# A change to a kernel

A Trainium2 kernel in Tile for eight cores. Each change is traced through the code before it is run; then its result is given, and at the end why.

## The inputs

From the reference program:

~~~python
kernel_name = 'mk_conv_preact_d2_conv_nhwc64_r2_232b6f'
~~~

The reference program's inputs, by name, type and shape, before any split over the cores:

~~~text
x: bfloat16 [8, 128, 128, 32]
L0_conv_w15: bfloat16 [5, 5, 96, 32]
L0_conv_b15: bfloat16 [32]
L0_conv_w25: bfloat16 [5, 5, 32, 32]
L0_conv_b25: bfloat16 [32]
L0_conv_w13: bfloat16 [3, 3, 96, 32]
L0_conv_b13: bfloat16 [32]
L0_conv_w23: bfloat16 [3, 3, 32, 32]
L0_conv_b23: bfloat16 [32]
L0_conv_w12: bfloat16 [2, 2, 96, 32]
L0_conv_b12: bfloat16 [32]
L0_conv_w22: bfloat16 [2, 2, 32, 32]
L0_conv_b22: bfloat16 [32]
L0_conv_wd1: bfloat16 [3, 3, 32, 32]
L0_conv_bd1: bfloat16 [32]
L0_conv_wd2: bfloat16 [3, 3, 32, 32]
L0_conv_bd2: bfloat16 [32]
L0_conv_wd3: bfloat16 [3, 3, 32, 32]
L0_conv_bd3: bfloat16 [32]
L0_conv_wca: bfloat16 [1, 1, 32, 96]
L0_conv_bca: bfloat16 [96]
L0_conv_wcb: bfloat16 [3, 3, 128, 32]
L0_conv_bcb: bfloat16 [32]
L0_conv_bn_gamma: bfloat16 [32]
L0_conv_bn_beta: bfloat16 [32]
L0_conv_bn_mean: bfloat16 [32]
L0_conv_bn_var: bfloat16 [32]
L0_conv_whf: bfloat16 [1, 1, 96, 32]
L0_conv_bhf: bfloat16 [32]
L1_conv_codebook: bfloat16 [512, 32]
~~~

## The kernel

This version passes the check below.

~~~python
import numpy as np
import concourse.bass as bass
import concourse.tile as tile
from concourse import mybir
AF = mybir.ActivationFunctionType
ALU = mybir.AluOpType
AX = mybir.AxisListType
F32 = mybir.dt.float32
F16 = mybir.dt.float16
BF16 = mybir.dt.bfloat16
I32 = mybir.dt.int32
U32 = mybir.dt.uint32
U16 = mybir.dt.uint16
def input_shard_spec():
    return {"x": (("core_a", "core_b", "hbm"), None, None, None)}
LAYOUT16 = {}
LAYOUT32 = {}
def _consts():
    p = np.arange(128)
    c = p % 32
    b = p // 32
    eye32 = (c[:, None] == c[None, :]).astype(np.float32)
    parts16 = []
    def add16(name, a):
        a = np.asarray(a, np.float32).reshape(128, -1)
        off = sum(q.shape[1] for q in parts16)
        LAYOUT16[name] = (off, a.shape[1])
        parts16.append(a)
    vl = np.zeros((128, 64))
    vh = np.zeros((128, 64))
    for h2 in range(64):
        vl[2 * h2, h2] = vl[2 * h2 + 1, h2] = 0.5
        vh[2 * h2, h2], vh[2 * h2 + 1, h2] = -0.5, 0.5
    add16("VL", vl)
    add16("VH", vh)
    add16("ID", np.eye(128))
    sgn = np.array([[1, -1, -1, 1], [1, -1, 1, -1], [1, 1, -1, -1], [1, 1, 1, 1]], np.float32)
    m1 = np.zeros((128, 128))
    for pb in range(4):
        for pos in range(4):
            for ch in range(32):
                m1[32 * pb + ch, 32 * pos + ch] = 0.5 * sgn[pos, pb]
    add16("M1", m1)
    m3 = np.zeros((128, 4, 128))
    for g in range(4):
        for pos in range(4):
            for ch in range(32):
                m3[32 * g + ch, g, 32 * pos + ch] = 0.5
    add16("M3", m3)
    sel = np.zeros((128, 2, 64))
    for pos in range(4):
        i, j = pos // 2, pos % 2
        for ch in range(32):
            sel[32 * pos + ch, i, 32 * j + ch] = 1
    add16("SEL", sel)
    ca = np.zeros((128, 128))
    ca[p % 32 == 0] = 1
    ca[p % 32 == 1] = 4096
    add16("CA", ca)
    add16("CB", np.full((128, 128), 128.0))
    add16("CC", np.full((128, 128), 1.0 / 32.0))
    add16("RB", np.full((128, 512), -3072.0))
    add16("RC", np.tile(np.where(np.arange(512) < 256, np.arange(512) / 512.0, 0.5), (128, 1)))
    k16 = np.concatenate(parts16, 1).astype(np.float16)
    parts32 = []
    def add32(name, a):
        a = np.asarray(a, np.float32).reshape(128, -1)
        off = sum(q.shape[1] for q in parts32)
        LAYOUT32[name] = (off, a.shape[1])
        parts32.append(a)
    add32("A", 0.25 * eye32)
    add32("B", 0.5 * eye32 * (b[:, None] == 0))
    add32("ONES", np.ones((128, 128)))
    add32("NHALF", np.full((128, 128), -0.5))
    add32("eps3", np.full((128, 1), 1e-3))
    add32("pm5", np.full((128, 1), -0.5))
    add32("pp5", np.full((128, 1), 0.5))
    add32("nm2", np.where(b == 0, -2.0, 0.0))
    add32("mhl", np.where(b >= 2, 1.0, 0.0))
    add32("slh", np.where(b < 2, -0.5, 0.5))
    add32("mh", np.where(c == 0, 1.0, 0.0))
    add32("mB", np.where(c == 1, 3072.0, 0.0))
    k32 = np.concatenate(parts32, 1).astype(np.float32)
    return k16, k32
def kernel(tc, ins, outs):
    nc = tc.nc
    PSUM = bass.MemoryType.PSUM
    k16, k32 = _consts()
    d16 = nc.inline_tensor(k16)
    d32 = nc.inline_tensor(k32)
    V, S, G, T = nc.vector, nc.scalar, nc.gpsimd, nc.tensor
    I = {k.replace("L0_conv_", "").replace("L1_conv_", ""): v for k, v in ins.items()}
    mm = T.matmul
    pools = []
    def pool(name, **kw):
        cm = tc.tile_pool(name=name, **kw)
        p = cm.__enter__()
        pools.append(cm)
        return p
    sp = pool("sb", bufs=1)
    dp = pool("db", bufs=2)
    def sb(name, shape, dt):
        return sp.tile(shape, dt, name=name)
    xs = sp.tile([128, 4096], BF16, tag="big0", name="xs")
    xv = I["x"][0].rearrange("h w c -> h (w c)")
    c16 = sb("c16", list(k16.shape), F16)
    c32 = sb("c32", list(k32.shape), F32)
    def K16(n):
        o, l = LAYOUT16[n]
        return c16[:, o:o + l]
    def K32(n):
        o, l = LAYOUT32[n]
        return c32[:, o:o + l]
    TB = {5: 0, 3: 25, 2: 34}
    w1r = sb("w1r", [128, 38, 32], BF16)
    vec = sb("vec", [16, 128], BF16)
    w2 = sb("w2", [128, 38, 32], BF16)
    wd = sb("wd", [128, 27, 32], BF16)
    wca = sb("wca", [128, 128], BF16)
    wcb = sb("wcb", [128, 9, 32], BF16)
    whf = sb("whf", [128, 32], BF16)
    cbn = sb("cbn", [128, 4, 32], BF16)
    V.memset(vec[:], 40.0)
    V.memset(w1r[0:32], 0.0)
    V.memset(wca[:, 0:32], 0.0)
    V.memset(whf[0:32], 0.0)
    nc.sync.dma_start(xs[:, 0:1024], xv[:, 0:1024])
    nc.scalar.dma_start(c16[:, :256], d16[:, :256])
    nc.scalar.dma_start(xs[:, 1024:2048], xv[:, 1024:2048])
    nc.sync.dma_start(xs[:, 2048:3072], xv[:, 2048:3072])
    nc.scalar.dma_start(xs[:, 3072:4096], xv[:, 3072:4096])
    nc.sync.dma_start(c32[:], d32[:])
    for k in (5, 3, 2):
        nc.scalar.dma_start(w1r[32:128, TB[k]:TB[k] + k * k, :], I["w1%d" % k].rearrange("a b i o -> i (a b) o"))
    names = ["b15", "b13", "b12", "b25", "b23", "b22", "bd1", "bd2", "bd3", "bcb", "bn_gamma", "bn_beta", "bn_mean", "bn_var", "bhf"]
    for r, n in enumerate(names):
        nc.sync.dma_start(vec[r:r + 1, :].rearrange("p (q c) -> p q c", q=4), I[n][:].unsqueeze(0).broadcast_to([4, 32]).unsqueeze(0))
    nc.sync.dma_start(vec[15:16, 32:128], I["bca"][:].unsqueeze(0))
    nc.sync.dma_start(cbn[:], I["codebook"].rearrange("(k p) c -> p k c", p=128))
    for k in (5, 3, 2):
        for q in range(4):
            nc.sync.dma_start(w2[32 * q:32 * q + 32, TB[k]:TB[k] + k * k, :], I["w2%d" % k].rearrange("a b i o -> i (a b) o"))
    nc.sync.dma_start(c16[:, 256:], d16[:, 256:])
    for l in range(3):
        for q in range(4):
            nc.sync.dma_start(wd[32 * q:32 * q + 32, 9 * l:9 * l + 9, :], I["wd%d" % (l + 1)].rearrange("a b i o -> i (a b) o"))
    for q in range(4):
        nc.sync.dma_start(wca[32 * q:32 * q + 32, 32:128], I["wca"][0, 0])
    nc.sync.dma_start(wcb[:], I["wcb"].rearrange("a b i o -> i (a b) o"))
    nc.sync.dma_start(whf[32:128], I["whf"][0, 0])
    def border(eng, t, p):
        R, C = t.shape[-2], t.shape[-1]
        eng.memset(t[:, 0:p, :], 0.0)
        eng.memset(t[:, R - p:R, :], 0.0)
        eng.memset(t[:, p:R - p, 0:p], 0.0)
        eng.memset(t[:, p:R - p, C - p:C], 0.0)
    H = sb("H", [128, 68, 68], F16)
    border(G, H, 2)
    Y = {k: sb("Y%d" % k, [128, 20, 68], F16) for k in (5, 3, 2)}
    for k in (5, 3, 2):
        border(G, Y[k], 2)
    D1 = sb("D1", [128, 8, 4, 68], F16)
    D2 = sb("D2", [128, 20, 68], F16)
    D3 = sb("D3", [128, 8, 4, 68], F16)
    border(G, D2, 2)
    for t in (D1, D3):
        G.memset(t[:, 0:2], 0.0)
        G.memset(t[:, 6:8], 0.0)
        G.memset(t[:, :, :, 0:2], 0.0)
        G.memset(t[:, :, :, 66:68], 0.0)
    P = sb("P", [128, 66, 66], F16)
    border(G, P, 1)
    def powr(out, a, e):
        G.tensor_tensor(out, a, K32("pm5" if e < 0 else "pp5"), op=ALU.pow)
    lh = sp.tile([128, 64, 2, 32], F16, tag="big1", name="lh")
    xp = xs[:].rearrange("h (w j c) -> h w j c", j=2, c=32)
    for q in range(4):
        sl = slice(16 * q, 16 * q + 16)
        V.tensor_tensor(lh[:, sl, 0, :], xp[:, sl, 0, :], xp[:, sl, 1, :], op=ALU.add)
        V.tensor_tensor(lh[:, sl, 1, :], xp[:, sl, 1, :], xp[:, sl, 0, :], op=ALU.subtract)
    st = sb("st", [128, 8, 6], F32)
    vt = sb("vt", [128, 16], F32)
    with tc.tile_pool(name="ps1", bufs=1, space=PSUM) as pp:
        for q in range(8):
            ps = pp.tile([128, 512], F32, tag="dw", bufs=5, name="dw")
            for w in range(8):
                w2i = 8 * q + w
                for bd in range(4):
                    mm(ps[32 * bd:32 * bd + 32, 64 * w:64 * w + 64], lh[:, w2i, bd // 2, :], K16("VH" if bd % 2 else "VL"),
                       start=(w == 0), stop=(w == 7), skip_group_check=True)
            S.activation(H[:, 2:66, 2 + 8 * q:10 + 8 * q].rearrange("p h w -> p w h"), ps[:].rearrange("p (w h) -> p w h", w=8), AF.Identity)
            V.bn_stats(st[:, q, :], ps[:])
        mv = sb("mv", [128, 2], F32)
        V.bn_aggr(mv[:], st[:])
        ex = sb("ex", [128, 1], F32)
        V.scalar_tensor_tensor(ex[:], mv[:, 0:1], mv[:, 0:1], mv[:, 1:2], op0=ALU.mult, op1=ALU.add)
        pst = pp.tile([128, 2], F32, tag="sm", bufs=2, name="pst")
        mm(pst[:, 0:1], K32("A"), ex[:], start=True, stop=True, skip_group_check=True)
        mm(pst[:, 1:2], K32("B"), mv[:, 0:1], start=True, stop=True, skip_group_check=True)
        sm = sb("sm", [128, 2], F32)
        V.tensor_copy(sm[:], pst[:])
        vv = sb("vv", [128, 1], F32)
        V.scalar_tensor_tensor(vv[:], sm[:, 1:2], sm[:, 1:2], sm[:, 0:1], op0=ALU.mult, op1=ALU.subtract)
        V.tensor_scalar(vv[:], vv[:], -1.0, 1e-5, op0=ALU.mult, op1=ALU.add)
        rs = sb("rs", [128, 1], F32)
        powr(rs[:], vv[:], -0.5)
        w1 = sb("w1", [128, 38, 32], F16)
        V.tensor_scalar(w1[:, 0:25], w1r[:, 0:25], rs[:], None, op0=ALU.mult)
        V.tensor_scalar(w1[:, 25:38], w1r[:, 25:38], rs[:], None, op0=ALU.mult)
    def lrelu(dst, u):
        V.scalar_tensor_tensor(dst, u, 0.3, u, op0=ALU.mult, op1=ALU.max)
    hs = sb("hs", [128, 1], F32)
    hfn = sp.tile([128, 64, 64], F16, tag="big2", name="hfn")
    dg = sb("dg", [128, 1], F32)
    M1s = sb("M1s", [128, 128], F16)
    M2 = sb("M2", [128, 4, 32], F16)
    bhp = sb("bhp", [128, 1], F32)
    bds = sb("bds", [128, 3], F32)
    sg = sb("sg", [128, 2], F32)
    vb = sb("vb", [128, 1], F32)
    def small():
        V.tensor_scalar(hs[:], sm[:, 1:2], K32("nm2"), rs[:], op0=ALU.mult, op1=ALU.mult)
        G.tensor_scalar(hfn[:], H[:, 2:66, 2:66], rs[:], hs[:], op0=ALU.mult, op1=ALU.add)
        V.tensor_scalar(dg[:], K32("mhl"), rs[:], 1.0, op0=ALU.mult, op1=ALU.add)
        V.tensor_scalar(M1s[:], K16("M1"), dg[:], None, op0=ALU.mult)
        for q in range(4):
            V.tensor_scalar(M2[:, q, :], whf[:], -0.5 if q < 2 else 0.5, None, op0=ALU.mult)
        V.tensor_scalar(bhp[:], vt[:, 14:15], K32("slh"), None, op0=ALU.mult)
        for l, e in enumerate((3, 5, 7)):
            V.tensor_scalar(bds[:, l:l + 1], vt[:, 6 + l:7 + l], 2.0 ** -e, None, op0=ALU.mult)
        V.tensor_tensor(vb[:], vt[:, 13:14], K32("eps3"), op=ALU.add)
        powr(vb[:], vb[:], -0.5)
        V.tensor_tensor(sg[:, 0:1], vb[:], vt[:, 10:11], op=ALU.mult)
        V.tensor_tensor(sg[:, 1:2], vt[:, 9:10], vt[:, 12:13], op=ALU.subtract)
        V.tensor_scalar(sg[:, 1:2], sg[:, 1:2], sg[:, 0:1], vt[:, 11:12], op0=ALU.mult, op1=ALU.add)
    cbT = sb("cbT", [128, 512], F32)
    cbq = sb("cbq", [128, 512], F32)
    tab = sb("tab", [128, 1536, 2], BF16)
    cmx = sb("cmx", [128, 2], F32)
    cm = sb("cm", [128, 1], F32)
    def codebook(pp):
        cbr = sb("cbr", [128, 4, 4, 32], BF16)
        for q in range(4):
            V.tensor_copy(cbr[:, :, q, :], cbn[:])
        cbe = sb("cbe", [128, 4, 2, 8, 16], BF16)
        for q in range(8):
            G.tensor_copy(cbe[:, :, :, q, :], cbn[:].rearrange("p k (q e) -> p k e q", e=2))
        zc = pp.tile([128, 4, 512], F32, tag="z", bufs=1, name="zc")
        pc = zc[:, 0]
        for k in range(4):
            mm(pc[:, 128 * k:128 * k + 128], cbr[:, k].rearrange("p q c -> p (q c)"), K16("ID"), start=(k == 0), stop=(k == 3), skip_group_check=True)
        V.tensor_copy(cbT[:], pc)
        V.tensor_tensor(cbq[:], cbT[:], cbT[:], op=ALU.mult)
        V.tensor_tensor(cbT[:, 256:], cbT[:, 256:], cbT[:, :256], op=ALU.subtract)
        G.memset(tab[:, 0:512], 0.0)
        G.memset(tab[:, 1024:1536], 0.0)
        for e in range(2):
            pt = zc[:, 1 + e]
            for k in range(4):
                mm(pt[:, 128 * k:128 * k + 128], cbe[:, k, e].rearrange("p q c -> p (q c)"), K16("ID"), start=(k == 0), stop=(k == 3), skip_group_check=True)
            S.activation(tab[:, 512:1024, e], pt, AF.Identity)
        pn = zc[:, 3]
        mm(pn, K32("NHALF")[0:32, :], cbq[0:32, :], start=True, stop=True)
        V.tensor_reduce(cmx[:, 0:1], pn, axis=AX.X, op=ALU.min)
        V.tensor_scalar(cmx[:, 0:1], cmx[:, 0:1], -1.0, 1e-30, op0=ALU.mult, op1=ALU.add)
        V.tensor_scalar(cmx[:, 1:2], cmx[:, 0:1], 2.0, None, op0=ALU.mult)
        powr(cm[:], cmx[:, 1:2], 0.5)
        V.tensor_tensor(cbq[:, 256:], cbq[:, 256:], cbq[:, :256], op=ALU.subtract)
    xf = sp.tile([128, 4, 64, 16], F16, tag="big0", name="xf")
    xg = sp.tile([128, 64, 64], F16, tag="big1", name="xg")
    st2 = sb("st2", [128, 8, 6], F32)
    am16 = sb("am16", [128, 512], F16)
    with tc.tile_pool(name="ps2", bufs=1, space=PSUM, reuse_waits="tile") as pp:
        for bi, k in enumerate((5, 3, 2)):
            ps = pp.tile([128, 2, 512], F32, tag="c1", bufs=2, name="c1")
            o = {5: 2, 3: 1, 2: 0}[k]
            for h in range(2):
                for t in range(k * k):
                    dy, dx = t // k - o, t % k - o
                    for g in range(4):
                        r0 = 2 + 16 * g + 8 * h + dy
                        mm(ps[32 * g:32 * g + 32, h, :], w1[:, TB[k] + t, :], H[:, r0:r0 + 8, 2 + dx:66 + dx],
                           start=(t == 0), stop=(t == k * k - 1), skip_group_check=True)
                if bi == 0 and h == 0:
                    pv = pp.tile([128, 4, 512], F32, tag="z", bufs=1, name="pv")[:, 0, 0:16]
                    mm(pv, vec[:], K16("ID")[0:16, 0:16], start=True, stop=True)
                    V.tensor_copy(vt[:], pv)
                u = dp.tile([128, 512], F16, tag="u1", name="u1")
                S.activation(u[:], ps[:, h, :], AF.Identity, bias=vt[:, bi:bi + 1])
                lrelu(Y[k][:, 2 + 8 * h:10 + 8 * h, 2:66], u[:].rearrange("p (a b) -> p a b", a=8))
            if bi == 0:
                small()
                codebook(pp)
            yk = Y[k]
            for g in range(4):
                if g > 0 and k != 2:
                    G.tensor_copy(yk[32 * g:32 * g + 32, 0:2, 2:66], yk[32 * g - 32:32 * g, 16:18, 2:66])
                if g < 3:
                    G.tensor_copy(yk[32 * g:32 * g + 32, 18:20, 2:66], yk[32 * g + 32:32 * g + 64, 2:4, 2:66])
        acc = sb("acc", [128, 4, 4, 64], F16)
        for bi, k in enumerate((5, 3, 2)):
            pz = pp.tile([128, 4, 512], F32, tag="z", bufs=1, name="z")
            o = {5: 2, 3: 1, 2: 0}[k]
            for t in range(k * k):
                dy, dx = t // k - o, t % k - o
                for c in range(4):
                    for g in range(4):
                        r0 = 2 + 4 * c + dy
                        mm(pz[32 * c:32 * c + 32, g, 0:256], w2[32 * g:32 * g + 32, TB[k] + t, :],
                           Y[k][32 * g:32 * g + 32, r0:r0 + 4, 2 + dx:66 + dx],
                           start=(t == 0), stop=(t == k * k - 1), skip_group_check=True)
            u = dp.tile([128, 4, 4, 64], F16, tag="u2", name="u2")
            S.activation(u[:].rearrange("p a g b -> p g a b"), pz[:, :, 0:256].rearrange("p g (a b) -> p g a b", a=4), AF.Identity, bias=vt[:, 3 + bi:4 + bi])
            if bi == 0:
                lrelu(acc[:], u[:])
            else:
                v = dp.tile([128, 4, 4, 64], F16, tag="v2", name="v2")
                lrelu(v[:], u[:])
                if bi == 1:
                    V.tensor_tensor(acc[:], acc[:], v[:], op=ALU.add)
                else:
                    V.tensor_tensor(D1[:, 2:6, :, 2:66].rearrange("p a g b -> p (a g) b"), acc[:].rearrange("p a g b -> p (a g) b"), v[:].rearrange("p a g b -> p (a g) b"), op=ALU.add)
        def halo_q(D):
            for c in range(4):
                e0, e1 = (V, G)[c % 2], (G, V)[c % 2]
                if c > 0:
                    e0.tensor_copy(D[32 * c:32 * c + 32, 0:2, :, 2:66].rearrange("p a g b -> p (a g) b"), D[32 * c - 32:32 * c, 4:6, :, 2:66].rearrange("p a g b -> p (a g) b"))
                else:
                    e0.tensor_copy(D[0:32, 0:2, 1:4, 2:66], D[96:128, 4:6, 0:3, 2:66])
                if c < 3:
                    e1.tensor_copy(D[32 * c:32 * c + 32, 6:8, :, 2:66].rearrange("p a g b -> p (a g) b"), D[32 * c + 32:32 * c + 64, 2:4, :, 2:66].rearrange("p a g b -> p (a g) b"))
                else:
                    e1.tensor_copy(D[96:128, 6:8, 0:3, 2:66], D[0:32, 2:4, 1:4, 2:66])
        def halo_g(D):
            for g in range(4):
                if g > 0:
                    V.tensor_copy(D[32 * g:32 * g + 32, 0:2, 2:66], D[32 * g - 32:32 * g, 16:18, 2:66])
                if g < 3:
                    G.tensor_copy(D[32 * g:32 * g + 32, 18:20, 2:66], D[32 * g + 32:32 * g + 64, 2:4, 2:66])
        def dil(l, src, quarter):
            pz = pp.tile([128, 4, 512], F32, tag="z", bufs=1, name="z")
            for t in range(9):
                dy, dx = 2 * (t // 3 - 1), 2 * (t % 3 - 1)
                for a in range(4):
                    for b in range(4):
                        if quarter:
                            rhs = src[32 * b:32 * b + 32, 2 + dy:6 + dy, a, 2 + dx:66 + dx]
                        else:
                            rhs = src[32 * b:32 * b + 32, 2 + 4 * a + dy:6 + 4 * a + dy, 2 + dx:66 + dx]
                        mm(pz[32 * a:32 * a + 32, b, 0:256], wd[32 * b:32 * b + 32, 9 * l + t, :], rhs,
                           start=(t == 0), stop=(t == 8), skip_group_check=True)
            sc = (2.0 ** -3, 2.0 ** -2, 2.0 ** -2)[l]
            if quarter:
                u = dp.tile([128, 4, 256], F16, tag="u3", name="u3")
                S.activation(u[:], pz[:, :, 0:256], AF.Identity, bias=bds[:, l:l + 1], scale=sc)
            else:
                u = dp.tile([128, 4, 4, 64], F16, tag="u2", name="u2")
                S.activation(u[:].rearrange("p a g b -> p g a b"), pz[:, :, 0:256].rearrange("p g (a b) -> p g a b", a=4), AF.Identity, bias=bds[:, l:l + 1], scale=sc)
            return u
        halo_q(D1)
        u = dil(0, D1, True)
        lrelu(D2[:, 2:18, 2:66], u[:].rearrange("p g (a b) -> p (g a) b", a=4))
        halo_g(D2)
        u = dil(1, D2, False)
        lrelu(D3[:, 2:6, :, 2:66].rearrange("p a g b -> p (a g) b"), u[:].rearrange("p a g b -> p (a g) b"))
        halo_q(D3)
        u = dil(2, D3, True)
        d3 = sb("d3", [128, 1024], F16)
        lrelu(d3[:], u[:].rearrange("p g n -> p (g n)"))
        S.preload_act_table(AF.Sigmoid)
        for h in range(2):
            pz = pp.tile([128, 4, 512], F32, tag="z", bufs=1, name="z")
            for g in range(4):
                mm(pz[:, g, :], wca[32 * g:32 * g + 32, :], d3[32 * g:32 * g + 32, 512 * h:512 * h + 512], start=True, stop=True)
            al = dp.tile([128, 4, 512], F16, tag="al", name="al")
            for g2 in range(2):
                S.activation(al[:, 2 * g2:2 * g2 + 2], pz[:, 2 * g2:2 * g2 + 2, :], AF.Sigmoid, bias=vt[:, 15:16], scale=2.0 ** 7)
            for g in range(4):
                r0 = 16 * g + 8 * h
                V.tensor_tensor(P[:, 1 + r0:9 + r0, 1:65], al[:, g].rearrange("p (a b) -> p a b", a=8), hfn[:, r0:r0 + 8, :], op=ALU.mult)
        S.preload_act_table(AF.Silu)
        pc = pp.tile([128, 2, 512], F32, tag="c1", bufs=2, name="c1")
        pL = sb("pL", [128, 1024], F16)
        for h in range(2):
            for t in range(9):
                dy, dx = t // 3 - 1, t % 3 - 1
                for g in range(4):
                    r0 = 1 + 16 * g + 8 * h + dy
                    mm(pc[32 * g:32 * g + 32, h, :], wcb[:, t, :], P[:, r0:r0 + 8, 1 + dx:65 + dx],
                       start=(t == 0), stop=(t == 8), skip_group_check=True)
            S.activation(pL[:, 512 * h:512 * h + 512], pc[:, h, :], AF.Silu, bias=sg[:, 1:2], scale=sg[:, 0:1])
        m3 = K16("M3").rearrange("p (g n) -> p g n", g=4)
        for h in range(2):
            for g in range(4):
                r0 = 16 * g + 8 * h
                ps = pp.tile([128, 512], F32, tag="c1", bufs=2, name="x1")
                mm(ps[:], M1s[:], H[:, 2 + r0:10 + r0, 2:66], start=True, stop=False)
                mm(ps[:], M2[:].rearrange("p q c -> p (q c)"), P[:, 1 + r0:9 + r0, 1:65], start=False, stop=False)
                mm(ps[:], m3[:, g, :], pL[:, 512 * h:512 * h + 512], start=False, stop=True)
                S.activation(xf[:, g, :, 8 * h:8 * h + 8].rearrange("p w h -> p h w"), ps[:].rearrange("p (h w) -> p h w", h=8), AF.Identity, bias=bhp[:])
                q = 4 * h + g
                V.bn_stats(st2[:, q, :], xf[:, g, :, 8 * h:8 * h + 8])
                ch = xf[:, g, :, 8 * h:8 * h + 8]
                if q == 0:
                    S.activation(am16[:], ps[:], AF.Abs, bias=bhp[:])
                else:
                    xa = dp.tile([128, 512], F16, tag="xa", name="xa")
                    S.activation(xa[:], ps[:], AF.Abs, bias=bhp[:])
                    V.tensor_tensor(am16[:], am16[:], xa[:], op=ALU.max)
                G.tensor_copy(xg[:, :, r0:r0 + 8], ch)
    with tc.tile_pool(name="ps3", bufs=1, space=PSUM, reuse_waits="tile") as pp:
        mv2 = sb("mv2", [128, 3], F32)
        V.bn_aggr(mv2[:, 0:2], st2[:])
        V.scalar_tensor_tensor(mv2[:, 1:2], mv2[:, 0:1], mv2[:, 0:1], mv2[:, 1:2], op0=ALU.mult, op1=ALU.add)
        pst = pp.tile([128, 2, 512], F32, tag="sc", bufs=4, name="pst2")[:, 0, 0:2]
        mm(pst, K32("A"), mv2[:, 0:2], start=True, stop=True)
        V.tensor_reduce(mv2[:, 2:3], am16[:], axis=AX.X, op=ALU.max)
        s2 = sb("s2", [128, 2], F32)
        V.tensor_copy(s2[:], pst)
        v2 = sb("v2s", [128, 1], F32)
        V.scalar_tensor_tensor(v2[:], s2[:, 0:1], s2[:, 0:1], s2[:, 1:2], op0=ALU.mult, op1=ALU.subtract)
        V.tensor_scalar(v2[:], v2[:], -1.0, 1e-5, op0=ALU.mult, op1=ALU.add)
        rs2 = sb("rs2", [128, 1], F32)
        powr(rs2[:], v2[:], -0.5)
        nm = sb("nm", [128, 1], F32)
        V.tensor_scalar(nm[:], s2[:, 0:1], -1.0, None, op0=ALU.mult)
        ab = sb("ab", [128, 2], F32)
        V.scalar_tensor_tensor(ab[:, 0:1], nm[:], s2[:, 0:1], mv2[:, 2:3], op0=ALU.max, op1=ALU.add)
        V.tensor_scalar(ab[:, 0:1], ab[:, 0:1], rs2[:], None, op0=ALU.mult)
        V.tensor_tensor(ab[:, 1:2], ab[:, 0:1], ab[:, 0:1], op=ALU.mult)
        pr = pp.tile([128, 2, 512], F32, tag="sc", bufs=4, name="pr")[:, 0, 0:1]
        mm(pr, K32("ONES"), ab[:, 1:2], start=True, stop=True)
        r2 = sb("r2", [128, 1], F32)
        V.tensor_copy(r2[:], pr)
        powr(r2[:], r2[:], 0.5)
        sc = sb("sc", [128, 1], F32)
        V.tensor_scalar(sc[:], r2[:], cm[:], cmx[:, 0:1], op0=ALU.mult, op1=ALU.add)
        V.reciprocal(sc[:], sc[:])
        V.tensor_scalar(sc[:], sc[:], 32000.0, None, op0=ALU.mult)
        nv = sb("nv", [128, 1], F32)
        V.tensor_scalar(nv[:], nm[:], rs2[:], None, op0=ALU.mult)
        L1 = sb("L1", [32, 128], F32)
        V.tensor_scalar(L1[:], K32("ONES")[0:32, :], nv[0:32], None, op0=ALU.mult)
        pb = pp.tile([128, 2, 512], F32, tag="sc", bufs=4, name="pb")[:, 0]
        mm(pb, K32("NHALF")[0:32, :], cbq[0:32, :], start=True, stop=False)
        mm(pb, L1[:], cbT[0:32, :], start=False, stop=True)
        mhs = sb("mhs", [128, 1], F32)
        V.tensor_tensor(mhs[:], K32("mh"), sc[:], op=ALU.mult)
        rA = sb("rA", [128, 512], F16)
        V.tensor_scalar(rA[:], pb, mhs[:], K32("mB"), op0=ALU.mult, op1=ALU.add)
        rc = sb("rc", [128, 1], F32)
        V.tensor_tensor(rc[:], rs2[:], sc[:], op=ALU.mult)
        cbs = sb("cbs", [128, 512], F16)
        V.tensor_scalar(cbs[:], cbT[:], rc[:], None, op0=ALU.mult)
        ident = K16("ID")
        sel = K16("SEL").rearrange("p (i n) -> p i n", i=2)
        ixs = [sb("ix%d" % i, [128, 17], U16) for i in range(2)]
        for t in ixs:
            V.memset(t[:], 512)
        evs = [sp.tile([128, 8, 512], BF16, tag="big2" if w == 7 else "ev%d" % w, name="ev%d" % w) for w in range(8)]
        obs = [sb("ob%d" % w, [128, 512], BF16) for w in range(8)]
        ov = outs[0].rearrange("r (h i) w c -> i h r (w c)", i=2)
        gts = {}
        tasks = [(W, s4, i) for W in range(8) for s4 in range(4) for i in range(2)]
        slot, keys = {}, {}
        def steps(n, step):
            W, s4, i = tasks[n]
            for j in range(2):
                q = 64 * i + 32 * j
                out = slot[n][:, j, :]
                if step == 0:
                    mm(out, xf[q:q + 32, s4, 8 * W:8 * W + 8, :].rearrange("p w h -> p (w h)"), cbs[q:q + 32, :], start=True, stop=False)
                elif step == 1:
                    mm(out, K16("CA")[q:q + 32, :], rA[q:q + 32, :], start=False, stop=False)
                elif step == 2:
                    mm(out, K16("CB")[q:q + 32, :], K16("RB")[q:q + 32, :], start=False, stop=False)
                else:
                    mm(out, K16("CC")[q:q + 32, :], K16("RC")[q:q + 32, :], start=False, stop=True)
        def fold(n):
            W, s4, i = tasks[n]
            rl = dp.tile([128, 2, 256], F32, tag="rl", bufs=3, name="rl")
            S.activation(rl[:], slot[n][:, :, 256:512], AF.Relu)
            for j in range(2):
                kc = 8 * j + 4 * i + s4
                V.tensor_tensor_reduce(dp.tile([128, 256], BF16, tag="junk", bufs=6, name="junk")[:], slot[n][:, j, 0:256], rl[:, j], 1.0, -1e9, ALU.add, ALU.max, keys[W][:, kc:kc + 1])
        def gather(W, key):
            ki = dp.tile([128, 16], I32, tag="ki", name="ki")
            V.tensor_scalar(ki[:], key[:], 512.0, None, op0=ALU.mult)
            ix = ixs[W % 2]
            V.tensor_scalar(ix[:, 0:16], ki[:].bitcast(U16).rearrange("p (n e) -> p n e", e=2)[:, :, 0], 511, 512, op0=ALU.bitwise_and, op1=ALU.bitwise_or)
            gt = dp.tile([128, 257], U32, tag="gt", name="gt")
            G.indirect_copy(gt[:], tab[:].rearrange("p n e -> p (n e)").bitcast(U32), ix[:], i_know_this_is_slow=True)
            gts[W] = gt
        def emit(W, cc):
            po = pp.tile([128, 2, 512], F32, tag="sc", bufs=4, name="po")[:, 0]
            for g in range(8):
                for i in range(2):
                    mm(po[64 * i:64 * i + 64, 64 * g:64 * g + 64], xg[:, 8 * W + g, :], sel[:, i, :],
                       start=(g == 0), stop=False, skip_group_check=True)
            gb = gts[W][:].bitcast(BF16)[:, 0:512].rearrange("p (j n e) -> p j n e", j=2, e=2)
            pov = po.rearrange("p (g j q e) -> p j e g q", g=8, j=2, e=2)
            for j in range(2):
                for e in range(2):
                    mm(pov[:, j, e], gb[:, j, :, e], ident, start=False, stop=(j == 1 and e == 1), skip_group_check=True)
            S.activation(obs[W][:], po, AF.Identity)
            cc.remote_dma_broadcast_einops(evs[W][:], obs[W][:], remote_sem=cc.sems[W], repeat="R p f -> S p R f")
        def store(W, cc):
            cc.wait_inc(cc.sems[W], 16, acquire=[evs[W][:]])
            for i in range(2):
                nc.sync.dma_start(ov[i][:, :, 512 * W:512 * W + 512], evs[W][64 * i:64 * i + 64])
        with tc.collective(replica_groups=[list(range(8))], shared_outs=[e[:] for e in evs], sems=8) as cc:
            for n in range(len(tasks) + 1):
                if n < len(tasks):
                    W = tasks[n][0]
                    if n % 8 == 0:
                        keys[W] = dp.tile([128, 16], F32, tag="key", name="key")
                    slot[n] = pp.tile([128, 2, 512], F32, tag="sc", bufs=4, name="sc")
                for a in range(2):
                    if n > 0:
                        steps(n - 1, 2 + a)
                    if n < len(tasks):
                        steps(n, a)
                if n > 0:
                    fold(n - 1)
                    W = tasks[n - 1][0]
                    if n % 8 == 0:
                        gather(W, keys[W])
                        if W > 1:
                            store(W - 2, cc)
                    if n % 8 == 5 and W > 0:
                        emit(W - 1, cc)
            emit(7, cc)
            store(6, cc)
            store(7, cc)
    for cm_ in reversed(pools):
        cm_.__exit__(None, None, None)
~~~

## The check

Each version is built for the chip and then run in the instruction-level simulator with its race detector on. The run must end, and the outputs must be finite and agree with the reference within bounds. A version can fail by a data race, a semaphore race, a deadlock, NaN or inf, wrong values, a read of memory that it has not written, or a refusal by the build. The simulator fills memory that was never written with NaN and refuses most reads of bytes that still belong to an earlier tile. Tile gives a tile its slot at its first write; tiles of one tag take their slots in the order in which the code first writes them, while other ready work may be reordered; a deadlock over slots is found when the kernel is built. The race detector takes semaphore waits and drains, with what follows from them, as order. Queue order serves between TensorE's matmuls and transposes, except in the row-tile case below; on another engine it does not order a compute instruction's write after an earlier compute instruction's read, whatever the distance. It also counts as data races, when nothing orders them, two engines on one PSUM bank and 32-partition quadrant, reads included; two matmuls from different row tiles of one tiling mode into one bank and quadrant; and two Pool instructions in which different Q7 cores both read or both write the same 16 partitions, the cores being counted from each operand's start partition. A wait on an engine's compute instruction covers its earlier compute instructions. Most reads of SBUF or PSUM bytes last written under another tensor's name are refused, padding included.

## Change 1, to the kernel above

~~~diff
--- before.py
+++ after.py
@@ -130,24 +130,24 @@
     nc.sync.dma_start(xs[:, 2048:3072], xv[:, 2048:3072])
     nc.scalar.dma_start(xs[:, 3072:4096], xv[:, 3072:4096])
     nc.sync.dma_start(c32[:], d32[:])
-    for k in (5, 3, 2):
-        nc.scalar.dma_start(w1r[32:128, TB[k]:TB[k] + k * k, :], I["w1%d" % k].rearrange("a b i o -> i (a b) o"))
+    for k in (2, 3, 5):
+        nc.sync.dma_start(w1r[32:128, TB[k]:TB[k] + k * k, :], I["w1%d" % k].rearrange("a b i o -> i (a b) o"))
+    nc.sync.dma_start(cbn[:], I["codebook"].rearrange("(k p) c -> p k c", p=128))
     names = ["b15", "b13", "b12", "b25", "b23", "b22", "bd1", "bd2", "bd3", "bcb", "bn_gamma", "bn_beta", "bn_mean", "bn_var", "bhf"]
     for r, n in enumerate(names):
-        nc.sync.dma_start(vec[r:r + 1, :].rearrange("p (q c) -> p q c", q=4), I[n][:].unsqueeze(0).broadcast_to([4, 32]).unsqueeze(0))
-    nc.sync.dma_start(vec[15:16, 32:128], I["bca"][:].unsqueeze(0))
-    nc.sync.dma_start(cbn[:], I["codebook"].rearrange("(k p) c -> p k c", p=128))
-    for k in (5, 3, 2):
+        (nc.sync, G)[r % 2].dma_start(vec[r:r + 1, :].rearrange("p (q c) -> p q c", q=4), I[n][:].unsqueeze(0).broadcast_to([4, 32]).unsqueeze(0))
+    G.dma_start(vec[15:16, 32:128], I["bca"][:].unsqueeze(0))
+    for k in (2, 3, 5):
         for q in range(4):
             nc.sync.dma_start(w2[32 * q:32 * q + 32, TB[k]:TB[k] + k * k, :], I["w2%d" % k].rearrange("a b i o -> i (a b) o"))
     nc.sync.dma_start(c16[:, 256:], d16[:, 256:])
+    nc.sync.dma_start(whf[32:128], I["whf"][0, 0])
     for l in range(3):
         for q in range(4):
             nc.sync.dma_start(wd[32 * q:32 * q + 32, 9 * l:9 * l + 9, :], I["wd%d" % (l + 1)].rearrange("a b i o -> i (a b) o"))
     for q in range(4):
         nc.sync.dma_start(wca[32 * q:32 * q + 32, 32:128], I["wca"][0, 0])
     nc.sync.dma_start(wcb[:], I["wcb"].rearrange("a b i o -> i (a b) o"))
-    nc.sync.dma_start(whf[32:128], I["whf"][0, 0])
     def border(eng, t, p):
         R, C = t.shape[-2], t.shape[-1]
         eng.memset(t[:, 0:p, :], 0.0)
@@ -155,19 +155,18 @@
         eng.memset(t[:, p:R - p, 0:p], 0.0)
         eng.memset(t[:, p:R - p, C - p:C], 0.0)
     H = sb("H", [128, 68, 68], F16)
-    border(G, H, 2)
+    border(V, H, 2)
     Y = {k: sb("Y%d" % k, [128, 20, 68], F16) for k in (5, 3, 2)}
-    for k in (5, 3, 2):
-        border(G, Y[k], 2)
-    D1 = sb("D1", [128, 8, 4, 68], F16)
-    D2 = sb("D2", [128, 20, 68], F16)
-    D3 = sb("D3", [128, 8, 4, 68], F16)
-    border(G, D2, 2)
-    for t in (D1, D3):
-        G.memset(t[:, 0:2], 0.0)
-        G.memset(t[:, 6:8], 0.0)
-        G.memset(t[:, :, :, 0:2], 0.0)
-        G.memset(t[:, :, :, 66:68], 0.0)
+    for k in (2, 3, 5):
+        border(V if k < 5 else G, Y[k], 2)
+    Dg = sb("Dg", [128, 20, 68], F16)
+    border(G, Dg, 2)
+    Ds = [sb("Ds%d" % i, [128, 2, 12, 68], F16) for i in range(3)]
+    for t in Ds:
+        G.memset(t[:, :, 0:2], 0.0)
+        G.memset(t[:, :, 10:12], 0.0)
+        G.memset(t[:, :, 2:10, 0:2], 0.0)
+        G.memset(t[:, :, 2:10, 66:68], 0.0)
     P = sb("P", [128, 66, 66], F16)
     border(G, P, 1)
     def powr(out, a, e):
@@ -238,15 +237,14 @@
     tab = sb("tab", [128, 1536, 2], BF16)
     cmx = sb("cmx", [128, 2], F32)
     cm = sb("cm", [128, 1], F32)
-    def codebook(pp):
+    def codebook(zb):
         cbr = sb("cbr", [128, 4, 4, 32], BF16)
         for q in range(4):
             V.tensor_copy(cbr[:, :, q, :], cbn[:])
         cbe = sb("cbe", [128, 4, 2, 8, 16], BF16)
         for q in range(8):
             G.tensor_copy(cbe[:, :, :, q, :], cbn[:].rearrange("p k (q e) -> p k e q", e=2))
-        zc = pp.tile([128, 4, 512], F32, tag="z", bufs=1, name="zc")
-        pc = zc[:, 0]
+        pc = zb[:, 2]
         for k in range(4):
             mm(pc[:, 128 * k:128 * k + 128], cbr[:, k].rearrange("p q c -> p (q c)"), K16("ID"), start=(k == 0), stop=(k == 3), skip_group_check=True)
         V.tensor_copy(cbT[:], pc)
@@ -255,11 +253,11 @@
         G.memset(tab[:, 0:512], 0.0)
         G.memset(tab[:, 1024:1536], 0.0)
         for e in range(2):
-            pt = zc[:, 1 + e]
+            pt = zb[:, 3 - e]
             for k in range(4):
                 mm(pt[:, 128 * k:128 * k + 128], cbe[:, k, e].rearrange("p q c -> p (q c)"), K16("ID"), start=(k == 0), stop=(k == 3), skip_group_check=True)
             S.activation(tab[:, 512:1024, e], pt, AF.Identity)
-        pn = zc[:, 3]
+        pn = zb[:, 3]
         mm(pn, K32("NHALF")[0:32, :], cbq[0:32, :], start=True, stop=True)
         V.tensor_reduce(cmx[:, 0:1], pn, axis=AX.X, op=ALU.min)
         V.tensor_scalar(cmx[:, 0:1], cmx[:, 0:1], -1.0, 1e-30, op0=ALU.mult, op1=ALU.add)
@@ -271,8 +269,31 @@
     st2 = sb("st2", [128, 8, 6], F32)
     am16 = sb("am16", [128, 512], F16)
     with tc.tile_pool(name="ps2", bufs=1, space=PSUM, reuse_waits="tile") as pp:
-        for bi, k in enumerate((5, 3, 2)):
-            ps = pp.tile([128, 2, 512], F32, tag="c1", bufs=2, name="c1")
+        def ztile():
+            return pp.tile([128, 4, 512], F32, tag="z", bufs=2, name="z")
+        def halo_g(D, up=True):
+            for g in range(4):
+                if g > 0 and up:
+                    V.tensor_copy(D[32 * g:32 * g + 32, 0:2, 2:66], D[32 * g - 32:32 * g, 16:18, 2:66])
+                if g < 3:
+                    G.tensor_copy(D[32 * g:32 * g + 32, 18:20, 2:66], D[32 * g + 32:32 * g + 64, 2:4, 2:66])
+        def halo_s(D):
+            def qd(c):
+                return D[32 * c:32 * c + 32]
+            for a in (0, 2):
+                V.tensor_copy(qd(a + 1)[:, :, 0:2, 2:66], qd(a)[:, :, 8:10, 2:66])
+                V.tensor_copy(qd(a)[:, :, 10:12, 2:66], qd(a + 1)[:, :, 2:4, 2:66])
+                G.tensor_copy(qd(a)[:, 1, 0:2, 2:66], qd(a + 1)[:, 0, 8:10, 2:66])
+                G.tensor_copy(qd(a + 1)[:, 0, 10:12, 2:66], qd(a)[:, 1, 2:4, 2:66])
+            V.tensor_copy(qd(2)[:, 0, 0:2, 2:66], qd(1)[:, 1, 8:10, 2:66])
+            V.tensor_copy(qd(1)[:, 1, 10:12, 2:66], qd(2)[:, 0, 2:4, 2:66])
+        def evac(pz, bias, scale):
+            u = dp.tile([128, 2, 512], F16, tag="u2", name="u2")
+            for p, b in ((0, 0), (1, 0), (0, 1)):
+                S.activation(u[64 * p:64 * p + 64, b], pz[64 * p:64 * p + 64, 2 * p + b], AF.Identity, bias=bias[64 * p:64 * p + 64], scale=scale)
+            V.tensor_scalar(u[64:128, 1], pz[64:128, 3], scale, bias[64:128], op0=ALU.mult, op1=ALU.add)
+            return u
+        def conv1(k, bi, ps, extra=None):
             o = {5: 2, 3: 1, 2: 0}[k]
             for h in range(2):
                 for t in range(k * k):
@@ -281,95 +302,105 @@
                         r0 = 2 + 16 * g + 8 * h + dy
                         mm(ps[32 * g:32 * g + 32, h, :], w1[:, TB[k] + t, :], H[:, r0:r0 + 8, 2 + dx:66 + dx],
                            start=(t == 0), stop=(t == k * k - 1), skip_group_check=True)
-                if bi == 0 and h == 0:
-                    pv = pp.tile([128, 4, 512], F32, tag="z", bufs=1, name="pv")[:, 0, 0:16]
-                    mm(pv, vec[:], K16("ID")[0:16, 0:16], start=True, stop=True)
-                    V.tensor_copy(vt[:], pv)
+            if extra:
+                extra()
+            for h in range(2):
                 u = dp.tile([128, 512], F16, tag="u1", name="u1")
                 S.activation(u[:], ps[:, h, :], AF.Identity, bias=vt[:, bi:bi + 1])
                 lrelu(Y[k][:, 2 + 8 * h:10 + 8 * h, 2:66], u[:].rearrange("p (a b) -> p a b", a=8))
-            if bi == 0:
-                small()
-                codebook(pp)
-            yk = Y[k]
-            for g in range(4):
-                if g > 0 and k != 2:
-                    G.tensor_copy(yk[32 * g:32 * g + 32, 0:2, 2:66], yk[32 * g - 32:32 * g, 16:18, 2:66])
-                if g < 3:
-                    G.tensor_copy(yk[32 * g:32 * g + 32, 18:20, 2:66], yk[32 * g + 32:32 * g + 64, 2:4, 2:66])
-        acc = sb("acc", [128, 4, 4, 64], F16)
-        for bi, k in enumerate((5, 3, 2)):
-            pz = pp.tile([128, 4, 512], F32, tag="z", bufs=1, name="z")
+            halo_g(Y[k], up=k != 2)
+        za, zb = ztile(), ztile()
+        conv1(2, 2, za[:, 0:2])
+        def pvec():
+            pv = zb[:, 2, 0:16]
+            mm(pv, vec[:], K16("ID")[0:16, 0:16], start=True, stop=True)
+            V.tensor_copy(vt[:], pv)
+            small()
+        conv1(3, 1, za[:, 2:4], pvec)
+        codebook(zb)
+        conv1(5, 0, zb[:, 0:2])
+        def conv2(k):
+            pz = ztile()
             o = {5: 2, 3: 1, 2: 0}[k]
             for t in range(k * k):
                 dy, dx = t // k - o, t % k - o
-                for c in range(4):
+                for h in range(2):
                     for g in range(4):
-                        r0 = 2 + 4 * c + dy
-                        mm(pz[32 * c:32 * c + 32, g, 0:256], w2[32 * g:32 * g + 32, TB[k] + t, :],
-                           Y[k][32 * g:32 * g + 32, r0:r0 + 4, 2 + dx:66 + dx],
+                        c = 2 * (g // 2) + h
+                        r0 = 2 + 8 * h + dy
+                        mm(pz[32 * c:32 * c + 32, g, :], w2[32 * g:32 * g + 32, TB[k] + t, :],
+                           Y[k][32 * g:32 * g + 32, r0:r0 + 8, 2 + dx:66 + dx],
                            start=(t == 0), stop=(t == k * k - 1), skip_group_check=True)
-            u = dp.tile([128, 4, 4, 64], F16, tag="u2", name="u2")
-            S.activation(u[:].rearrange("p a g b -> p g a b"), pz[:, :, 0:256].rearrange("p g (a b) -> p g a b", a=4), AF.Identity, bias=vt[:, 3 + bi:4 + bi])
-            if bi == 0:
-                lrelu(acc[:], u[:])
-            else:
-                v = dp.tile([128, 4, 4, 64], F16, tag="v2", name="v2")
-                lrelu(v[:], u[:])
-                if bi == 1:
-                    V.tensor_tensor(acc[:], acc[:], v[:], op=ALU.add)
+            return evac(pz, vt[:, {5: 3, 3: 4, 2: 5}[k]:{5: 4, 3: 5, 2: 6}[k]], 1.0)
+        def strips(D, s):
+            return D[:, s, 2:10, 2:66]
+        def r8(ap):
+            return ap.rearrange("p (a b) -> p a b", a=8)
+        u = conv2(2)
+        v2 = sb("v2", [128, 2, 512], F16)
+        for b in range(2):
+            lrelu(v2[:, b], u[:, b])
+        u = conv2(3)
+        for b in range(2):
+            v3 = dp.tile([128, 512], F16, tag="v3", name="v3")
+            lrelu(v3[:], u[:, b])
+            V.tensor_tensor(strips(Ds[0], b), r8(v3[:]), r8(v2[:, b]), op=ALU.add)
+        halo_s(Ds[0])
+        u = conv2(5)
+        for b in range(2):
+            lrelu(strips(Ds[1], b), r8(u[:, b]))
+        halo_s(Ds[1])
+        def tap(l, pz, D, strip, h, t, start, stop):
+            dy, dx = 2 * (t // 3 - 1), 2 * (t % 3 - 1)
+            for c in range(4):
+                if strip:
+                    g = 2 * (c // 2) + h
+                    rhs = D[32 * c:32 * c + 32, h, 2 + dy:10 + dy, 2 + dx:66 + dx]
                 else:
-                    V.tensor_tensor(D1[:, 2:6, :, 2:66].rearrange("p a g b -> p (a g) b"), acc[:].rearrange("p a g b -> p (a g) b"), v[:].rearrange("p a g b -> p (a g) b"), op=ALU.add)
-        def halo_q(D):
-            for c in range(4):
-                e0, e1 = (V, G)[c % 2], (G, V)[c % 2]
-                if c > 0:
-                    e0.tensor_copy(D[32 * c:32 * c + 32, 0:2, :, 2:66].rearrange("p a g b -> p (a g) b"), D[32 * c - 32:32 * c, 4:6, :, 2:66].rearrange("p a g b -> p (a g) b"))
-                else:
-                    e0.tensor_copy(D[0:32, 0:2, 1:4, 2:66], D[96:128, 4:6, 0:3, 2:66])
-                if c < 3:
-                    e1.tensor_copy(D[32 * c:32 * c + 32, 6:8, :, 2:66].rearrange("p a g b -> p (a g) b"), D[32 * c + 32:32 * c + 64, 2:4, :, 2:66].rearrange("p a g b -> p (a g) b"))
-                else:
-                    e1.tensor_copy(D[96:128, 6:8, 0:3, 2:66], D[0:32, 2:4, 1:4, 2:66])
-        def halo_g(D):
-            for g in range(4):
-                if g > 0:
-                    V.tensor_copy(D[32 * g:32 * g + 32, 0:2, 2:66], D[32 * g - 32:32 * g, 16:18, 2:66])
-                if g < 3:
-                    G.tensor_copy(D[32 * g:32 * g + 32, 18:20, 2:66], D[32 * g + 32:32 * g + 64, 2:4, 2:66])
-        def dil(l, src, quarter):
-            pz = pp.tile([128, 4, 512], F32, tag="z", bufs=1, name="z")
-            for t in range(9):
-                dy, dx = 2 * (t // 3 - 1), 2 * (t % 3 - 1)
-                for a in range(4):
-                    for b in range(4):
-                        if quarter:
-                            rhs = src[32 * b:32 * b + 32, 2 + dy:6 + dy, a, 2 + dx:66 + dx]
-                        else:
-                            rhs = src[32 * b:32 * b + 32, 2 + 4 * a + dy:6 + 4 * a + dy, 2 + dx:66 + dx]
-                        mm(pz[32 * a:32 * a + 32, b, 0:256], wd[32 * b:32 * b + 32, 9 * l + t, :], rhs,
-                           start=(t == 0), stop=(t == 8), skip_group_check=True)
-            sc = (2.0 ** -3, 2.0 ** -2, 2.0 ** -2)[l]
-            if quarter:
-                u = dp.tile([128, 4, 256], F16, tag="u3", name="u3")
-                S.activation(u[:], pz[:, :, 0:256], AF.Identity, bias=bds[:, l:l + 1], scale=sc)
-            else:
-                u = dp.tile([128, 4, 4, 64], F16, tag="u2", name="u2")
-                S.activation(u[:].rearrange("p a g b -> p g a b"), pz[:, :, 0:256].rearrange("p g (a b) -> p g a b", a=4), AF.Identity, bias=bds[:, l:l + 1], scale=sc)
-            return u
-        halo_q(D1)
-        u = dil(0, D1, True)
-        lrelu(D2[:, 2:18, 2:66], u[:].rearrange("p g (a b) -> p (g a) b", a=4))
-        halo_g(D2)
-        u = dil(1, D2, False)
-        lrelu(D3[:, 2:6, :, 2:66].rearrange("p a g b -> p (a g) b"), u[:].rearrange("p a g b -> p (a g) b"))
-        halo_q(D3)
-        u = dil(2, D3, True)
+                    g = 2 * (c // 2) + h
+                    rhs = D[32 * c:32 * c + 32, 2 + 8 * h + dy:10 + 8 * h + dy, 2 + dx:66 + dx]
+                mm(pz[32 * g:32 * g + 32, c, :], wd[32 * c:32 * c + 32, 9 * l + t, :], rhs, start=start, stop=stop, skip_group_check=True)
+        UP, MID, DN = (0, 1, 2), (3, 4, 5), (6, 7, 8)
+        pz = ztile()
+        for t in range(9):
+            for h in range(2):
+                tap(0, pz, Ds[0], True, h, t, t == 0, False)
+        for h in range(2):
+            for t in MID:
+                tap(0, pz, Ds[1], True, h, t, False, False)
+        for t in UP + DN:
+            for h in range(2):
+                tap(0, pz, Ds[1], True, h, t, False, t == 8)
+        u = evac(pz, bds[:, 0:1], 2.0 ** -3)
+        for b in range(2):
+            lrelu(Dg[:, 2 + 8 * b:10 + 8 * b, 2:66], r8(u[:, b]))
+        halo_g(Dg)
+        pz = ztile()
+        for t in MID:
+            tap(1, pz, Dg, False, 0, t, t == 3, False)
+        for a, b in ((MID, DN), (UP, UP), (DN, ())):
+            for i in range(3):
+                tap(1, pz, Dg, False, 1, a[i], a[i] == 3, a[i] == 8)
+                if b:
+                    tap(1, pz, Dg, False, 0, b[i], False, b[i] == 2)
+        u = evac(pz, bds[:, 1:2], 2.0 ** -2)
+        for b in range(2):
+            lrelu(strips(Ds[2], b), r8(u[:, b]))
+        halo_s(Ds[2])
+        pz = ztile()
+        for h in range(2):
+            for t in MID:
+                tap(2, pz, Ds[2], True, h, t, t == 3, False)
+        for t in UP + DN:
+            for h in range(2):
+                tap(2, pz, Ds[2], True, h, t, False, t == 8)
+        u = evac(pz, bds[:, 2:3], 2.0 ** -2)
         d3 = sb("d3", [128, 1024], F16)
-        lrelu(d3[:], u[:].rearrange("p g n -> p (g n)"))
+        for b in range(2):
+            lrelu(d3[:, 512 * b:512 * b + 512], u[:, b])
         S.preload_act_table(AF.Sigmoid)
         for h in range(2):
-            pz = pp.tile([128, 4, 512], F32, tag="z", bufs=1, name="z")
+            pz = ztile()
             for g in range(4):
                 mm(pz[:, g, :], wca[32 * g:32 * g + 32, :], d3[32 * g:32 * g + 32, 512 * h:512 * h + 512], start=True, stop=True)
             al = dp.tile([128, 4, 512], F16, tag="al", name="al")
@@ -379,33 +410,36 @@
                 r0 = 16 * g + 8 * h
                 V.tensor_tensor(P[:, 1 + r0:9 + r0, 1:65], al[:, g].rearrange("p (a b) -> p a b", a=8), hfn[:, r0:r0 + 8, :], op=ALU.mult)
         S.preload_act_table(AF.Silu)
-        pc = pp.tile([128, 2, 512], F32, tag="c1", bufs=2, name="c1")
+        pc = ztile()
         pL = sb("pL", [128, 1024], F16)
         for h in range(2):
-            for t in range(9):
+            for t in MID + UP + DN:
                 dy, dx = t // 3 - 1, t % 3 - 1
                 for g in range(4):
                     r0 = 1 + 16 * g + 8 * h + dy
                     mm(pc[32 * g:32 * g + 32, h, :], wcb[:, t, :], P[:, r0:r0 + 8, 1 + dx:65 + dx],
-                       start=(t == 0), stop=(t == 8), skip_group_check=True)
+                       start=(t == 3), stop=(t == 8), skip_group_check=True)
             S.activation(pL[:, 512 * h:512 * h + 512], pc[:, h, :], AF.Silu, bias=sg[:, 1:2], scale=sg[:, 0:1])
         m3 = K16("M3").rearrange("p (g n) -> p g n", g=4)
         for h in range(2):
+            px = ztile()
             for g in range(4):
                 r0 = 16 * g + 8 * h
-                ps = pp.tile([128, 512], F32, tag="c1", bufs=2, name="x1")
-                mm(ps[:], M1s[:], H[:, 2 + r0:10 + r0, 2:66], start=True, stop=False)
-                mm(ps[:], M2[:].rearrange("p q c -> p (q c)"), P[:, 1 + r0:9 + r0, 1:65], start=False, stop=False)
-                mm(ps[:], m3[:, g, :], pL[:, 512 * h:512 * h + 512], start=False, stop=True)
-                S.activation(xf[:, g, :, 8 * h:8 * h + 8].rearrange("p w h -> p h w"), ps[:].rearrange("p (h w) -> p h w", h=8), AF.Identity, bias=bhp[:])
+                mm(px[:, g], M1s[:], H[:, 2 + r0:10 + r0, 2:66], start=True, stop=False)
+                mm(px[:, g], M2[:].rearrange("p q c -> p (q c)"), P[:, 1 + r0:9 + r0, 1:65], start=False, stop=False)
+            for g in range(4):
+                r0 = 16 * g + 8 * h
+                ps = px[:, g]
+                mm(ps, m3[:, g, :], pL[:, 512 * h:512 * h + 512], start=False, stop=True)
+                S.activation(xf[:, g, :, 8 * h:8 * h + 8].rearrange("p w h -> p h w"), ps.rearrange("p (h w) -> p h w", h=8), AF.Identity, bias=bhp[:])
                 q = 4 * h + g
                 V.bn_stats(st2[:, q, :], xf[:, g, :, 8 * h:8 * h + 8])
                 ch = xf[:, g, :, 8 * h:8 * h + 8]
                 if q == 0:
-                    S.activation(am16[:], ps[:], AF.Abs, bias=bhp[:])
+                    S.activation(am16[:], ps, AF.Abs, bias=bhp[:])
                 else:
                     xa = dp.tile([128, 512], F16, tag="xa", name="xa")
-                    S.activation(xa[:], ps[:], AF.Abs, bias=bhp[:])
+                    S.activation(xa[:], ps, AF.Abs, bias=bhp[:])
                     V.tensor_tensor(am16[:], am16[:], xa[:], op=ALU.max)
                 G.tensor_copy(xg[:, :, r0:r0 + 8], ch)
     with tc.tile_pool(name="ps3", bufs=1, space=PSUM, reuse_waits="tile") as pp:
~~~

### Trace

1. Hunks in order.
 - DMA block: the `w1r` loads move to `nc.sync` in order 2, 3, 5; `cbn` and `whf` move earlier; `vec` rows alternate between `nc.sync` and `G`.
 - Borders: H, Y2 and Y3 move to `V`; D1, D2, D3 become `Dg` [128,20,68] and three `Ds` [128,2,12,68].
 - `codebook(zb)`: uses banks 2 and 3 of a tile passed in.
 - ps2 pool: one tag "z", bufs=2, 4 banks each. `halo_g` moves earlier and gains `up=True`; new `halo_s`, `evac`, `conv1`.
 - Order: `conv1(2)` in za banks 0-1, `conv1(3)` in za banks 2-3 with `pvec`, `codebook`, `conv1(5)` in zb banks 0-1, then `conv2`, `tap`, dilated layers.
 - Tail: `pc` and `px` come from `ztile()`, with taps in order MID, UP, DN.

2. DMA block. Does a new issuing engine change dtype legality? `xs` (BF16) already receives `I["x"]` by `nc.sync`, and a cast DMA is SWDGE only, so no evidence of a cast appears. A plain DMA from `G` is allowed. Rows r odd (1, 3, ..., 13) and row 15 go through `G`, even rows through `nc.sync`; every row 0..15 is written once over `V.memset(vec[:], 40.0)`. Each DMA follows the memset by a tracked write-after-write. Row 15 columns 0..31 keep 40.0, as intended for the sigmoid bias. Closed.

3. Borders. `Ds` rows 0:2 and 10:12 are zeroed over all 68 columns, and rows 2:10 get columns 0:2 and 66:68. The interior 2:10, 2:66 is written by `strips`. A tap reads rows 2+dy..9+dy with dy in -2..2, so 0..11, and columns 0..67: all covered. The step closes.

4. Space. SBUF: D1+D2+D3 were 4352+2720+4352 = 11424 bytes; now 2720+3·3264 = 12512. `acc` and the new `v2` cancel at 2048. Two v2 and two u3 slots of 2048 go, and two v3 slots of 1024 come. The total shrinks. PSUM: 2 tiles × 4 banks = 8 banks, which fits.

5. Row tiles in one bank for `conv2`. Output is `pz[32 * c:32 * c + 32, g, :]` with weights at 32g, so bank g receives only row tile g. For g=0: c=0,1; g=3: c=2,3. In `tap` the output is `pz[32 * g:..., c, :]` with weights at 32c: bank c receives only row tile c. No two row tiles meet in a bank within a tile.

6. Flags. `tap(1)`: h=0 gets 3,4,5, then 6,7,8, then 0,1,2, with start at 3 and stop at 2; h=1 gets 3,4,5,0,1,2,6,7,8, with start at 3 and stop at 8. The two h values land in different quadrants of bank c, so a start in one leaves the other's bits alone, as the Trainium skill's PSUM page gives clearing per bank × quadrant. `tap(0)` starts at t=0 of `Ds[0]` and never again for `Ds[1]`, so it sums both sources; convolution is linear, so this replaces the old sum in D1. In `pc` the first tap is 3 and start is `t == 3`. All close.

7. Geometry. `conv2` puts block g half h at quadrant 2(g//2)+h, bank g. `evac` takes quadrants 2p and 2p+1 of bank 2p+b: rows 32p+16b+8h of the image, in strip b. First case p=0,b=0: rows 0 and 8 for quadrants 0 and 1. Last case p=1,b=1: rows 48 and 56. `halo_s` copies upward for quadrant 1 strip 0 from quadrant 0 strip 0 (row 8 from row 0), quadrant 0 strip 1 from quadrant 1 strip 0 (row 16 from row 8), and quadrant 2 strip 0 from quadrant 1 strip 1 (row 32 from row 24). Those are the right neighbours. Quadrant 0 strip 0 top and quadrant 3 strip 1 bottom stay zero. `tap` with strip=True then returns block layout, rows 16g+8(c%2). This matches `Dg[:, 2 + 8 * b:10 + 8 * b, ...]`.

8. `evac` operands. `V.tensor_scalar(u[64:128, 1], pz[64:128, 3], scale, bias[64:128], ...)` has one PSUM input, an immediate and a [64,1] pointer. Its partitions match, and only one tensor input is in PSUM. The banks read are exactly the written quadrants. Closed.

9. `codebook(zb)`: bank 2 holds `pv`, then `pc`, then e=1; bank 3 holds e=0, then `pn`. Each reuse is a tracked access within one tile. `cbn` is loaded earlier. Slots: za and zb are first written in that order; `conv2(2)` takes za's slot after the `conv1(2)` and `conv1(3)` evacuations, which precede it in the code. No cycle shows.

10. `vt`, since its producer moved. It is created by `vt = sb("vt", [128, 16], F32)`, with no memset. The only write is `V.tensor_copy(vt[:], pv)` inside `pvec`. Who reads it first? `conv1(2, 2, za[:, 0:2])` runs with `extra=None`, so `if extra: extra()` does nothing. It goes straight on to h=0: `S.activation(u[:], ps[:, h, :], AF.Identity, bias=vt[:, bi:bi + 1])` with bi=2, which is `vt[:, 2:3]`. The same read occurs at h=1.

11. Could `pvec` still come before that read? `def pvec()` only follows the `conv1(2, ...)` call, and the function runs inside `conv1(3, 1, za[:, 2:4], pvec)`, after conv1(3)'s 72 matmuls are written (9 taps × 4 groups × 2 h). Dependencies are drawn in code order, so a later write becomes write-after-read against the earlier activation; the activation cannot be made to wait for it. The old code wrote `vt` in the `bi == 0 and h == 0` branch, before the first activation. Here the first two activations have no producer for their bias.

12. Does another write fill the bytes? `vt` is its own name in `sp` with bufs=1, and the `vec` memset and DMAs fill `vec`, not `vt`. The tile has not even had its first write when it is read. So the bias for b12 is a read of memory never written. Had it been let through, those bytes would hold NaN, which would pass through `u` and `lrelu` into `Y[2]`.

13. Remaining places, briefly. `small()` is called inside `pvec` after the `vt` copy, so its own `vt` reads are in order, and `sg` and `bds` follow. `conv1(3)` and `conv1(5)` read `vt` after `pvec`. In `px`, four banks each take start, M2 and then m3, one full-height group per bank; nothing disturbs them.

14. Weighing. Layouts, flags, banks and space all close. One fault stands and does not depend on a schedule: `conv1(2)` uses `vt[:, 2:3]` as its bias before anything has written `vt`. It should be met first, as a read of unwritten memory (possibly already at build, since the tile has no slot by then). NaN in the outputs is the next most likely form of the same fault.

Verdict before the run: it reads memory that it has not written, or goes out of bounds (chance of passing: 3 in 100).

### Result

The version read memory that it had not written, or went out of bounds.

~~~text
concourse.bass_interp.WorkerFailure: Worker process crashed during simulation: 1 (exit code 1), 2 (exit code 1), 3 (exit code 1), 4 (exit code 1), 5 (exit code 1), 6 (exit code 1), 7 (exit code 1), 8 (exit code 1)
Worker 1 raised RuntimeError: Attempt to read data for sbuf tensor vt_229 (id: 28) accessed memory that's uninitialized
(The other workers' errors are in this exception's `raised`, and on stderr.)
~~~

## Trying a fix

Steps 10 to 12 found this fault. The refused read of `vt_229` (id 28), reported by Worker 1, is the bias `vt[:, 2:3]` in `conv1(2)`. The copy into `vt` must precede it in code order; `small()` can keep its place in `conv1(3)`.

~~~diff
--- before.py
+++ after.py
@@ -311,11 +311,10 @@
             halo_g(Y[k], up=k != 2)
         za, zb = ztile(), ztile()
-        conv1(2, 2, za[:, 0:2])
         def pvec():
             pv = zb[:, 2, 0:16]
             mm(pv, vec[:], K16("ID")[0:16, 0:16], start=True, stop=True)
             V.tensor_copy(vt[:], pv)
-            small()
-        conv1(3, 1, za[:, 2:4], pvec)
+        conv1(2, 2, za[:, 0:2], pvec)
+        conv1(3, 1, za[:, 2:4], small)
         codebook(zb)
         conv1(5, 0, zb[:, 0:2])
~~~

`pvec` now runs after the matmuls of `conv1(2)` and before its two activations, so every read of `vt` has a producer. The first writes keep the order za, zb, and bank 2 of zb is free for `pv`. No tile or byte is added. The remaining risk is a fault in the untested strip layout, the halo copies or the Pool accesses, which the early stop hid; their indices and flags close on recount. Chance of passing: 82 in 100.

The patched version passed the check.

The run confirms that every read of `vt` now follows its one write and that the strips, halos, flags and slots pass with it; nothing was run on a chip. The patch cures the fault. Both activations of `conv1(2)` now wait for the transpose and the copy, and so for the `vec` loads, which the bias needs anyway. `small()` after `conv1(3)`'s matmuls was not tested apart. No other place needs mending.

## Why change 1 failed

The rule comes from the check: a version can fail by a read of memory that it has not written. The missing producer comes from the code, since Tile draws its dependencies in code order and a write that stands later cannot feed an earlier read.

Before the change the copy stood before the first activation, in the branch `if bi == 0 and h == 0:`.

A chip would be harmed (not run): the b12 bias would be whatever the SBUF bytes held, and it would flow into `Y[2]`.

The trace in hindsight. Steps 10 and 11 decided it, and they hold. Recounted: conv1(3) has 9 × 4 × 2 = 72 matmuls; the D tiles go from 11424 to 12512 bytes. Step 14 left open whether the build would object; the message shows that the build finished and the simulator refused the read. The layout, flag and bank arguments of steps 5 to 9 are borne out by the patched version, which keeps those lines, as far as the simulator goes.

To carry over. When a reordered series of calls receives a shared tile's only producer through an optional hook, find the first call that reads the tile and check that the hook is passed to that call or an earlier one, and that inside the call it runs before the read.
